# A change to a kernel

A Trainium2 kernel in raw Bass. Each change is traced through the code before it is run; then its result is given, and at the end why.

## The inputs

From the reference program:

~~~python
kernel_name = 'mk_perceiver_d2_seqx_r8_2aa58b'
~~~

The reference program's inputs, by name, type and shape:

~~~text
x: float32 [8, 32, 512]
ctx_4096: float32 [8, 512, 512]
mask_1x1xSxS2_ff0: float32 [1, 1, 32, 512]
L0_xattn_Wq: float32 [512, 4096]
L0_xattn_Wk: float32 [512, 1024]
L0_xattn_Wv: float32 [512, 1024]
L0_xattn_Wo: float32 [4096, 512]
L0_xattn_q_norm_w: float32 [128]
L0_xattn_k_norm_w: float32 [128]
L0_attn_up_w: float32 [128, 512]
L0_attn_gate_w: float32 [128, 512]
L0_attn_local_point: float32 [128]
L0_attn_local_approx_output: float32 [512, 128]
L0_attn_fuse_weight: float32 [512, 128, 6]
L0_attn_discount_factor: float32 [6]
L0_attn_ffn_gate_w: float32 [1248, 512]
L0_attn_ffn_up_w: float32 [1248, 512]
L0_attn_ffn_down_w: float32 [512, 1248]
L0_ffn_w1q: float32 [1376, 128]
L0_ffn_a1: float32 [2, 512]
L0_ffn_b1: float32 [1376, 2]
L0_ffn_w3q: float32 [1376, 128]
L0_ffn_a3: float32 [2, 512]
L0_ffn_b3: float32 [1376, 2]
L0_ffn_w2q: float32 [512, 344]
L0_ffn_a2: float32 [2, 1376]
L0_ffn_b2: float32 [512, 2]
L1_xattn_Wq: float32 [4096, 512]
L1_xattn_Wk: float32 [1024, 512]
L1_xattn_Wv: float32 [1024, 512]
L1_xattn_Wo: float32 [512, 4096]
L1_xattn_q_norm_w: float32 [128]
L1_xattn_k_norm_w: float32 [128]
L1_attn_Wq: float32 [512, 512]
L1_attn_Wk: float32 [128, 512]
L1_attn_Wv: float32 [128, 512]
L1_attn_Wo: float32 [512, 512]
L1_ffn_gate_w: float32 [16, 512]
L1_ffn_w_gate_up: float32 [16, 256, 512]
L1_ffn_w_down: float32 [16, 512, 128]
L1_ffn_shared_w_gate_up: float32 [1024, 512]
L1_ffn_shared_w_down: float32 [512, 512]
~~~

## The kernel

This version passes the check below. Parts that the changes do not touch are left out, as marked.

~~~python
from contextlib import ExitStack
import numpy as np
import concourse.bass as bass
from concourse import mybir
ALU = mybir.AluOpType
ACT = mybir.ActivationFunctionType
AX = mybir.AxisListType
F32 = mybir.dt.float32
F32R = mybir.dt.float32r
P = 128
B, SEQ, D = 8, 32, 512
TOK = B * SEQ
TT = TOK // P
BT = P // SEQ
DC = D // P
CTX = 512
# ... lines 17 to 19 left out
UNIT_H = 4
UNITS = B * KVH // UNIT_H
UW = UNIT_H * HD
# ... lines 23 to 28 left out
def need(eng, sem, value):
    if isinstance(value, int) and value <= 0:
        return
    eng.wait_ge(sem, value)
# ... lines 33 to 36 left out
def as_f32(ap):
    return ap.bitcast(F32)
class Space:
# ... lines 40 to 50 left out
    def twins(self, name, shape):
        if self.region is not None:
            return self.region.twins(name, shape)
        at = self.nc.sbuf_base
        raw = self.sb(name, shape)
# ... lines 56 to 60 left out
        sem = self.nc.alloc_semaphore(f"{self.tag}_{name}")
# ... lines 62 to 73 left out
        self.stage = stage
# ... lines 75 to 115 left out
class KeyValueWeights:
    HALVES = 2
# ... lines 118 to 120 left out
        self.raw, lo = s.twins("wkv_lo", [P, 4, DC * UW])
# ... lines 122 to 126 left out
    def part(self, ap, n):
        at, width = n % self.HALVES, DC * UW // self.HALVES
        return ap[:, self.order[n // self.HALVES], at * width:(at + 1) * width]
    def load(self, sp, i):
        sp.dma_start(self.raw[:, self.order[i], :], self.src[self.order[i]]).then_inc(self.loaded[i], 16)
# ... lines 132 to 135 left out
    def make_lo(self, dve, n):
        dve.wait_ge(self.hi_ready, n + 1)
        self.nc.vector.tensor_tensor(self.part(self.split[1], n), self.part(self.raw, n),
                                     as_f32(self.part(self.split[0], n)), ALU.subtract).then_inc(self.lo_ready, 1)
# ... lines 140 to 148 left out
def is_at(i, value):
    return isinstance(i, int) and i == value
# ... lines 151 to 182 left out
class Context:
# ... lines 184 to 186 left out
        self.raw, lo = s.twins("cT_lo", [P, CT, DC * P])
# ... lines 188 to 200 left out
    def make_lo(self, dve, b, k):
        dve.wait_ge(self.hi_ready, CT * b + k + 1)
        self.nc.vector.tensor_tensor(self.split[1][:, k, :], self.raw[:, k, :],
                                     as_f32(self.split[0][:, k, :]), ALU.subtract).then_inc(self.lo_ready, 1)
    def wait_tile(self, pe, b, k):
        pe.wait_ge(self.lo_ready, CT * b + k + 1)
class OutputWeights:
# ... lines 208 to 218 left out
    def raw(self, n):
# ... lines 220 to 222 left out
    def load(self, sp, n):
        sp.dma_start(self.raw(n), self.src[n]).then_inc(self.loaded[n % self.RING], 16)
# ... lines 225 to 229 left out
    def make_lo(self, dve, i):
        hi, lo = self.tile(i // 2)
        dve.wait_ge(self.hi_ready, i + 1)
        self.nc.vector.tensor_tensor(self.half(lo, i), self.half(self.raw(i // 2), i), as_f32(self.half(hi, i)),
                                     ALU.subtract).then_inc(self.lo_ready, 1)
    def wait_tile(self, pe, n):
        pe.wait_ge(self.lo_ready, 2 * n + 2)
class OutputProjection:
    PARTS = [(n, t) for n in range(4) for t in range(TT)] + [(n, t) for t in range(TT) for n in range(4, 8)]
    RING = 4
    def __init__(self, nc, s, x, oT, wo, context, ybank, ot_ready, v_proj):
        self.nc, self.x, self.oT, self.wo, self.ybank = nc, x, oT, wo, ybank
# ... lines 242 to 245 left out
        self.added = s.sem("y_added")
# ... lines 247 to 260 left out
    def make_lo(self, dve, q):
        dve.wait_ge(self.o_hi, q + 1)
        self.nc.vector.tensor_tensor(self.place(self.split[1], q), self.heads(q),
                                     as_f32(self.place(self.split[0], q)), ALU.subtract).then_inc(self.o_lo, 1)
# ... lines 265 to 274 left out
    def add(self, dve, t):
        dve.wait_ge(self.used, len(self.PARTS) - (TT - 1 - t) * 4)
        self.nc.vector.tensor_tensor(self.x[:, t, :], self.x[:, t, :], self.ybank[t],
                                     ALU.add).then_inc(self.added, 1)
def queries(layer, ctx, banks, ahead=None):
# ... lines 280 to 328 left out
    def place(act, n):
        if n < 0:
            return
        bank = tbank[n % 2][:, :]
# ... lines 333 to 347 left out
    def sync(sp):
# ... lines 349 to 369 left out
        if vl is not None:
            sp.wait_ge(vl_ready, 2 * TT)
            sp.wait_ge(vl_rest, 2 * TT)
            for part in range(2):
                sp.dma_start(g["vlat_dram"][part].rearrange("(t p) n -> p t n", p=P),
                             as_f32(vl[:, part, :, :])).then_inc(vl_stored, 16)
    def gpsimd(pool):
# ... lines 377 to 385 left out
        for n in range(NN):
# ... lines 387 to 393 left out
            nc.gpsimd.tensor_tensor(ms[:, k, :], ss[:, k, :], const[:, 1, :], ALU.add).then_inc(meaned, 1)
# ... lines 395 to 397 left out
    def tensor(pe):
# ... lines 399 to 406 left out
        def project(t, wt, bank, before=None):
# ... lines 408 to 414 left out
        for n in range(N0):
            tile, t = divmod(n, TT)
            def before(c):
# ... lines 418 to 426 left out
            project(t, stream.tile(tile), pbank[n % SLOTS], before).then_inc(projected, 1)
# ... lines 428 to 444 left out
    def scalar(act):
        def first_tile(half):
            stream.make_hi(act, 0, half, projected, TT)
        if ahead:
            lora.scalar(act, mix, first_tile)
        for t in range(TT):
            if first:
                for c in (2 * t, 2 * t + 1):
                    stream.make_first_hi(act, c)
            ln.make_hi(act, t)
        def square(n):
            k = n % SLOTS
            act.wait_ge(projected, n + 1)
            need(act, summed, n - 1)
            nc.scalar.activation(sq[:, k % 2, :], pbank[k][:], ACT.Square, scale=HD ** -0.5).then_inc(squared, 1)
        act.wait_ge(norm_ready, 2)
        for n in range(N0):
            tile, t = divmod(n, TT)
            if t == 0 and tile + 1 < NQ:
                for half in range(2):
                    stream.make_hi(act, tile + 1, half, projected, TT)
            square(n)
            place(act, n - LAG)
            if kv_half(n) is not None:
                kvw.make_hi(act, kv_half(n))
            if tile == NQ - 1 and not NL:
                for k in (2 * t, 2 * t + 1):
                    context.make_hi(act, 0, k)
        for j in range(NL):
            square(N0 + j)
            place(act, N0 + j - LAG)
            kvw.make_hi(act, 2 * kvw.HALVES + j)
        if NL:
            for j in range(2 * TT):
                half, t = divmod(j, TT)
                context.make_hi(act, 0, j)
                act.wait_ge(vl_proj, j + 1)
                if j == 0:
                    act.wait_ge(stream.lo_ready, 2 * (NQ - stream.skip))
                nc.scalar.activation(vl[:, 0, t, half * UW:(half + 1) * UW], pbank[j][:],
                                     ACT.Copy).then_inc(vl_ready, 1)
                if j < LAG:
                    place(act, NN - LAG + j)
        else:
            place(act, NN - LAG)
    def vector(dve):
        def head_norm():
            dve.wait_ge(small_loaded, 16)
            nc.vector.tensor_tensor(nk[:, 2:3], nk[:, 0:1], nk[:, 1:2], ALU.mult).then_inc(norm_ready, 1)
            dve.wait_ge(norm_ready, 1)
            nc.vector.tensor_scalar(nk[:, 3:4], nk[:, 2:3], HD ** -0.5, None,
                                    ALU.mult).then_inc(norm_ready, 1)
        def first_tile(half):
            stream.make_lo(dve, 0, half)
        if ahead:
            lora.vector(dve, mix, head_norm, first_tile)
            lora.add(dve, 0)
            dve.wait_ge(lora.added, 1)
# ... lines 503 to 505 left out
            dve.wait_ge(lora.added, 2)
# ... lines 507 to 526 left out
        def sums(n):
# ... lines 528 to 530 left out
            nc.vector.tensor_reduce(ss[:, k, :], heads(sq[:, k % 2, :]), AX.X,
                                    ALU.add).then_inc(summed, 1)
        def normalise(n):
# ... lines 534 to 538 left out
            nc.vector.tensor_tensor(heads(xn[:, k, :]), heads(pbank[k][:, :]),
                                    rstd[:, k, :].unsqueeze(2).broadcast_to([P, UNIT_H, HD]),
                                    ALU.mult).then_inc(normed, 1)
# ... lines 542 to 558 left out
        if NL:
            for j in range(2 * TT):
# ... lines 561 to 563 left out
                nc.vector.tensor_tensor(vl[:, 1, t, half * UW:(half + 1) * UW], pbank[j][:],
                                        as_f32(vl[:, 0, t, half * UW:(half + 1) * UW]),
                                        ALU.subtract).then_inc(vl_rest, 1)
# ... lines 567 to 579 left out
SD = D // SH
SKW = SKV * SD
SHALF = P // SEQ
# ... lines 583 to 585 left out
class Region:
    def __init__(self, nc, tag, start, end):
        self.nc, self.tag, self.at, self.end = nc, tag, -(-start // 64) * 64, end
# ... lines 589 to 599 left out
    def twins(self, name, shape):
        at = self.at
        return self.sb(name, shape), self.nc.alloc_sbuf_tensor_at(f"{self.tag}_{name}_r", shape, F32R, offset=at)
    def split(self, name, shape):
        at = self.at
        raw = self.sb(name + "_raw", shape)
        return raw, (self.sb(name + "_hi", shape, F32R),
                     self.nc.alloc_sbuf_tensor_at(f"{self.tag}_{name}_lo", shape, F32R, offset=at))
class LayerNormSteps:
# ... lines 609 to 628 left out
    def root(self, pool, t):
        pool.wait_ge(self.eps_added, 1)
        pool.wait_ge(self.mv_done, t + 1)
        self.nc.gpsimd.tensor_scalar(self.rstd[:, t, 0:1], self.mv[:, t, 1:2], EPS_LN, None,
                                     ALU.add).then_inc(self.eps_added, 1)
# ... lines 634 to 636 left out
    def normalise(self, dve, t):
        dve.wait_ge(self.rstd_done, t + 1)
        self.nc.vector.tensor_scalar(self.xn[:, t, :], self.x[:, t, :], self.mv[:, t, 0:1],
                                     self.rstd[:, t, 1:2], ALU.subtract, ALU.mult).then_inc(self.normed, 1)
# ... lines 641 to 648 left out
    def bank(self, t):
        return self.banks[t][:, :].rearrange("p (c k) -> p c k", c=DC)
    def make_hi(self, act, t):
        act.wait_ge(self.transposed, t + 1)
        self.nc.scalar.activation(self.part(0, t), self.bank(t), ACT.Copy).then_inc(self.hi_ready, 1)
    def make_lo(self, dve, t):
        dve.wait_ge(self.hi_ready, t + 1)
        self.nc.vector.tensor_tensor(self.part(1, t), self.bank(t), as_f32(self.part(0, t)),
                                     ALU.subtract).then_inc(self.lo_ready, 1)
class SelfAttention:
    NG = BT * SKV
    QK = D + SKW
    def __init__(self, nc, s, g, a, spare, early, late, banks):
# ... lines 662 to 701 left out
        self.y_done, self.added = s.sem("s_y_done"), s.sem("s_added")
# ... lines 703 to 712 left out
    def place_values(self, sp):
        for t in range(TT):
# ... lines 715 to 719 left out
            for f in range(2):
                for h in range(SHALF):
                    at = (f * SHALF + h) * SD
# ... lines 723 to 730 left out
    def kv_split_lo(self, dve):
        dve.wait_ge(self.kv_hi, 1)
        self.nc.vector.tensor_tensor(self.wkv[1][:], self.kv_raw[:], as_f32(self.wkv[0][:]),
                                     ALU.subtract).then_inc(self.kv_lo, 1)
    def half(self, ap, i):
        return ap[:, i * DC * D // 2:(i + 1) * DC * D // 2]
    def wide_hi(self, act, n):
        i = n % 2
        raw, pair, loaded = (self.q_raw, self.wq, self.q_loaded) if n < 2 else (self.o_raw, self.wo, self.o_loaded)
        act.wait_ge(loaded, 16)
        self.nc.scalar.activation(self.half(pair[0], i), self.half(raw, i), ACT.Copy).then_inc(self.qo_hi, 1)
    def wide_lo(self, dve, n):
        i = n % 2
        raw, pair = (self.q_raw, self.wq) if n < 2 else (self.o_raw, self.wo)
        dve.wait_ge(self.qo_hi, n + 1)
        self.nc.vector.tensor_tensor(self.half(pair[1], i), self.half(raw, i), as_f32(self.half(pair[0], i)),
                                     ALU.subtract).then_inc(self.qo_lo, 1)
# ... lines 748 to 753 left out
    def tensor(self, pe):
        nc, ln = self.nc, self.ln
        def product(t, w, n, at, chunks=range(DC)):
# ... lines 757 to 796 left out
        def turn_p(g):
            t, i = g // 2, g % 2
            pe.wait_ge(self.e_done, g + 1)
            for j in range(BT):
                at = (i * BT + j) * SHALF
# ... lines 802 to 852 left out
    def ybank(self, t):
# ... lines 854 to 857 left out
    def scalar(self, act, after):
        nc = self.nc
        def copy_v(t):
            act.wait_ge(self.proj, t + 1)
            nc.scalar.activation(self.v[:, t, :], self.wide[t][:, D + SKW:D + 2 * SKW], ACT.Copy).then_inc(self.v_read, 1)
        def place_q(t):
            act.wait_ge(self.qk_tr, t + 1)
            nc.scalar.activation(self.qT[:, t, :, :, :],
                                 self.first[t][:, :].rearrange("p (r b n) -> p b r n", r=SREP, b=BT),
                                 ACT.Copy).then_inc(self.q_read, 1)
        def exponential(g):
            act.wait_ge(self.e_in, g + 1)
            half = self.groups(self.p, g)
            nc.scalar.activation(half, half, ACT.Exp, scale=SD ** -0.5).then_inc(self.e_done, 1)
        def place_p(g):
            t, i = g // 2, g % 2
            act.wait_ge(self.p_tr, g + 1)
            nc.scalar.activation(self.pT[:, t, i * BT:(i + 1) * BT, :],
                                 (self.first, self.second)[t][i][:, :].rearrange("p (i n) -> p i n", i=BT),
                                 ACT.Copy).then_inc(self.pt_read, 1)
        def copy_o(t):
            act.wait_ge(self.o_done, 2 * t + 2)
            nc.scalar.activation(self.oraw[:, t, :], self.wide[t][:, 0:D], ACT.Copy).then_inc(self.o_read, 1)
        def o_hi(t):
            act.wait_ge(self.o_ready, t + 1)
            nc.scalar.activation(self.oT[0][:, t, :, :], self.o[:, t, :, :], ACT.Copy).then_inc(self.o_hi, 1)
        copy_v(0)
        self.ln.make_hi(act, 1)
        after.first_hi(act)
        place_q(0)
        copy_v(1)
        place_q(1)
        exponential(0)
        place_p(0)
        exponential(1)
        place_p(1)
        exponential(2)
        exponential(3)
        copy_o(0)
        place_p(2)
        place_p(3)
        o_hi(0)
        copy_o(1)
        o_hi(1)
    def vector(self, dve, after):
# ... lines 903 to 914 left out
        def rope_sum(t):
            nc.vector.tensor_tensor(self.qk[:, t, :, :], source(t), table(0, 0, SD), ALU.mult).then_inc(self.turned, 1)
            dve.wait_ge(self.turned, t + 1)
            nc.vector.tensor_tensor(self.qk[:, t, :, :], self.qk[:, t, :, :], self.rot[:, t, :, :],
                                    ALU.add).then_inc(self.roped, 1)
        def key_blocks(t):
            dve.wait_ge(self.qk_tr, t + 1)
            nc.vector.tensor_tensor(
                self.kT[:, t, :, :, :],
                self.second[t][:, 0:P].rearrange("p (b n) -> p b n", b=BT).unsqueeze(2).broadcast_to([P, BT, SKV, SEQ]),
                self.blocks[:, :].unsqueeze(1).unsqueeze(3).broadcast_to([P, BT, SKV, SEQ]), ALU.mult).then_inc(self.k_read, 1)
        def shifted(g):
# ... lines 927 to 931 left out
            nc.vector.tensor_tensor(self.groups(self.p, g), scores,
                                    self.groups(self.mx, g).unsqueeze(2).broadcast_to([P, self.NG // 2, SEQ]),
                                    ALU.subtract).then_inc(self.e_in, 1)
        def sums(t):
            dve.wait_ge(self.e_done, 2 * t + 2)
            nc.vector.tensor_reduce(self.sm[:, t, :], self.p[:, t, :, :], AX.X, ALU.add).then_inc(self.summed, 1)
# ... lines 938 to 944 left out
        def normalised(t):
# ... lines 946 to 949 left out
            nc.vector.tensor_tensor(self.o[:, t, :, :].rearrange("p r (b n) -> p r b n", b=BT),
                                    by_repeat(self.wide[t][:, D:2 * D]), by_repeat(self.oraw[:, t, :]),
                                    ALU.mult).then_inc(self.o_ready, 1)
        def o_rest(t):
            dve.wait_ge(self.o_hi, t + 1)
            nc.vector.tensor_tensor(self.oT[1][:, t, :, :], self.o[:, t, :, :], as_f32(self.oT[0][:, t, :, :]),
                                    ALU.subtract).then_inc(self.o_lo, 1)
# ... lines 957 to 979 left out
    def add(self, dve, t):
        dve.wait_ge(self.y_done, t + 1)
        self.nc.vector.tensor_tensor(self.x[:, t, :], self.x[:, t, :], self.ybank(t)[:, :],
                                     ALU.add).then_inc(self.added, 1)
def attend(layer, ctx, banks, border, follow=None, then=None):
# ... lines 985 to 1044 left out
    after = None
    if follow is not None:
        spare = layer.spare
        after = SelfAttention(nc, s, g, follow, spare,
                              Region(nc, "s", start, layer.zone[1]), Region(nc, "s", kvw.start, kvw.end),
                              {"first": (vbank, ktbank), "second": kbank, "wide": (sbank, pobanks)})
# ... lines 1051 to 1122 left out
    def gpsimd(pool):
        def step(b, hf):
            _, _, u = parts(b, hf)
            opening = is_at(b, 0) and hf == 0
            at = 2 if opening else 0
# ... lines 1128 to 1130 left out
            for k in range(CT):
# ... lines 1132 to 1141 left out
                nc.gpsimd.tensor_tensor(ms[:, k % 2, :], ss[:, k % 2, :], const[:, 1, :],
                                        ALU.add).then_inc(k_mean, 1)
# ... lines 1144 to 1146 left out
                if k == at:
                    nc.gpsimd.tensor_tensor(flat(q[1]), mine, as_f32(flat(q[0])),
                                            ALU.subtract).then_inc(q_lo, 1)
                    if tail:
                        latent_keys(b, hf, u)
        def latent_keys(b, hf, u):
# ... lines 1153 to 1158 left out
            nc.gpsimd.tensor_tensor(kT[1][:, hf, :, CTX:KEYS], own, as_f32(kT[0][:, hf, :, CTX:KEYS]),
                                    ALU.subtract).then_inc(kl_lo, 1)
# ... lines 1161 to 1284 left out
    def scalar(act):
# ... lines 1286 to 1303 left out
        def tail_heads(a, k, bank):
# ... lines 1305 to 1308 left out
            for row in range(2):
                nc.scalar.activation(pTs[row * ROWS:(row + 1) * ROWS, k % 2, :],
                                     bank[0:SEQ, TAIL_T:TAIL_T + P], ACT.Copy).then_inc(pt_tail, 1)
# ... lines 1312 to 1369 left out
    def vector(dve):
        def lo_of_k(n, kb, kk):
            dve.wait_ge(kt_hi, n + 1)
            nc.vector.tensor_tensor(kT[1][:, kb, :, kk * P:(kk + 1) * P],
                                    ktbank[:, :].rearrange("p (h n) -> p h n", h=UNIT_H),
                                    as_f32(kT[0][:, kb, :, kk * P:(kk + 1) * P]),
                                    ALU.subtract).then_inc(kt_lo, 1)
# ... lines 1377 to 1379 left out
        def maximum(a, k, bank):
# ... lines 1381 to 1383 left out
            else:
                nc.vector.tensor_tensor_reduce(
                    out=sm[:, k % 2, :], in0=bank[:, 0:CTX], in1=mask[:], scale=-1.0, scalar=3.4e38,
                    op0=ALU.add, op1=ALU.min, accum_out=nmax[:, k:k + 1]).then_inc(m_done, 1)
# ... lines 1388 to 1398 left out
        def ot_place(a, b, hf, kk, bank):
            dve.wait_ge(o_done, a + 1)
            nc.vector.tensor_copy(
                qT[:, bass.ds(b, 1), (hf * UNIT_H + kk) * GROUP:(hf * UNIT_H + kk + 1) * GROUP, :]
                .rearrange("p b h q -> p (b h q)"),
                bank[:, 0:P]).then_inc(ot_ready, 1)
        def step(b, hf):
            attends, lags, u = parts(b, hf)
            for k in range(CT):
# ... lines 1408 to 1415 left out
                nc.vector.tensor_reduce(ss[:, k % 2, :],
                                        sq[:, :].rearrange("p (h d) -> p h d", h=UNIT_H),
                                        AX.X, ALU.add).then_inc(k_summed, 1)
# ... lines 1419 to 1430 left out
                need(dve, kt_done, n - 1)
                nc.vector.tensor_tensor(
# ... lines 1433 to 1435 left out
                    ALU.mult).then_inc(k_normed, 1)
# ... lines 1437 to 1444 left out
                if is_at(b, 0) and hf == 0 and k < LATE:
                    kvw.make_lo(dve, EARLY + k)
                if hf == 1 and k > 0 and not is_at(b, B - 1):
                    context.make_lo(dve, b + 1, k - 1)
                if hf == 0 and k == 0 and not is_at(b, 0):
# ... lines 1450 to 1457 left out
        def finish():
# ... lines 1459 to 1482 left out
            out.add(dve, 0)
            if then:
                dve.wait_ge(out.added, 1)
# ... lines 1486 to 1489 left out
            if after is not None:
                dve.wait_ge(out.added, 1)
# ... lines 1492 to 1495 left out
            out.add(dve, 1)
            dve.wait_ge(out.added, TT)
# ... lines 1498 to 1502 left out
class GatedTiles:
    RING = 4
    GU = 2 * DC * P
    WIDTH = GU + D
    def __init__(self, nc, s, xT, homes, gubank, ybank):
        self.nc, self.xT, self.gubank, self.ybank = nc, xT, gubank, ybank
        self.stage = homes["stage"].sb("stage", [P, self.RING, self.WIDTH])
        self.gu = homes["gu"].pair("gu", [P, 2, self.GU])
        self.dn = homes["dn"].pair("dn", [P, 2, D])
        self.sg = homes["act"].sb("sg", [P, 2, TOK])
        self.a = homes["act"].sb("a", [P, 2, TOK])
        self.raw = homes["act"].sb("raw", [P, TOK])
# ... lines 1515 to 1518 left out
        self.dn_hi_sem = s.sem("dn_hi")
        self.dn_lo_sem = s.sem("dn_lo")
        self.gu_done_sem = s.sem("gu_done")
        self.silu_done_sem = s.sem("silu_done")
        self.a_raw_sem = s.sem("a_raw")
        self.a_done_sem = s.sem("a_done")
        self.act_hi_sem = s.sem("act_hi")
        self.act_lo_sem = s.sem("act_lo")
        self.down_done_sem = s.sem("down_done")
    def load(self, sp, src, f, k):
        need(sp, self.dn_lo_sem, f - self.RING + 1)
        sp.dma_start(self.stage[:, k, :], src).then_inc(self.loaded[k], 16)
    def gu_hi(self, act, f, i, k):
        act.wait_ge(self.loaded[k], i * 16 + 16)
        need(act, self.gu_done_sem, f - 1)
        self.nc.scalar.activation(self.gu[0][:, k % 2, :], self.stage[:, k, :self.GU],
                                  ACT.Copy).then_inc(self.gu_hi_sem, 1)
    def gu_lo(self, dve, f, k):
        dve.wait_ge(self.gu_hi_sem, f + 1)
        self.nc.vector.tensor_tensor(self.gu[1][:, k % 2, :], self.stage[:, k, :self.GU],
                                     as_f32(self.gu[0][:, k % 2, :]), ALU.subtract).then_inc(self.gu_lo_sem, 1)
    def scalar(self, act, f, i, k, last, ahead=False):
        nc, h = self.nc, k % 2
        if not last and not ahead:
            self.gu_hi(act, f + 1, i + (k + 1) // self.RING, (k + 1) % self.RING)
        act.wait_ge(self.gu_done_sem, f + 1)
        need(act, self.a_done_sem, f - 1)
        nc.scalar.activation(self.sg[:, h, :], self.gubank[h][:, 0:TOK], ACT.Silu).then_inc(self.silu_done_sem, 1)
        need(act, self.down_done_sem, f - 1)
        nc.scalar.activation(self.dn[0][:, h, :], self.stage[:, k, self.GU:], ACT.Copy).then_inc(self.dn_hi_sem, 1)
        act.wait_ge(self.a_done_sem, f + 1)
        nc.scalar.activation(self.act[0][:, h, :], self.a[:, h, :], ACT.Copy).then_inc(self.act_hi_sem, 1)
    def vector(self, dve, f, k, last, combine=None, ahead=False):
        nc, h = self.nc, k % 2
        if not last and not ahead:
            self.gu_lo(dve, f + 1, (k + 1) % self.RING)
        dve.wait_ge(self.silu_done_sem, f + 1)
        need(dve, self.act_hi_sem, f - 1)
        if combine is None:
            nc.vector.tensor_tensor(self.a[:, h, :], self.sg[:, h, :], self.gubank[h][:, TOK:2 * TOK],
                                    ALU.mult).then_inc(self.a_done_sem, 1)
        else:
            bank, sem, value, before = combine
            nc.vector.tensor_tensor(self.raw[:], self.sg[:, h, :], self.gubank[h][:, TOK:2 * TOK],
                                    ALU.mult).then_inc(self.a_raw_sem, 1)
            dve.wait_ge(sem, value)
            dve.wait_ge(self.a_raw_sem, before + 1)
            nc.vector.tensor_tensor(self.a[:, h, :], self.raw[:], bank, ALU.mult).then_inc(self.a_done_sem, 1)
        dve.wait_ge(self.dn_hi_sem, f + 1)
        nc.vector.tensor_tensor(self.dn[1][:, h, :], self.stage[:, k, self.GU:], as_f32(self.dn[0][:, h, :]),
                                ALU.subtract).then_inc(self.dn_lo_sem, 1)
# ... lines 1570 to 1575 stand in the diff
        pe.wait_ge(self.gu_lo_sem, f + 1)
        need(pe, self.a_done_sem, f - 1)
        for part in range(2):
            for c in range(DC):
                at = (part * DC + c) * P
                last = mm3(nc, self.gubank[h][:, part * TOK + lo:part * TOK + hi],
                           tuple(w[:, h, at:at + P] for w in self.gu),
                           tuple(v[:, c, lo:hi] for v in self.xT), c == 0, c == DC - 1)
            if part == 0 and between is not None:
                between()
        if half != 0:
            last.then_inc(self.gu_done_sem, 1)
    def down(self, pe, f, k, start, stop, first_half=None):
        nc, h = self.nc, k % 2
# ... lines 1590 to 1595 stand in the diff
                last.then_inc(first_half, 1)
        last.then_inc(self.down_done_sem, 1)
def split_tile(nc, act=None, dve=None, dst=None, src=None, hi_done=None, lo_done=None):
    if act is not None:
        nc.scalar.activation(dst[0], src, ACT.Copy).then_inc(hi_done, 1)
    else:
        nc.vector.tensor_tensor(dst[1], src, as_f32(dst[0]), ALU.subtract).then_inc(lo_done, 1)
class Mixer:
    NT = TAYLOR + 1
    def __init__(self, nc, s, g, a, early, late, banks):
        self.nc, self.s, self.x, self.a = nc, s, g["x"], a
        self.NF = a["mix_ffn"].shape[0]
        NT = self.NT
        assert NT <= self.NF - 2
        self.G = GatedTiles(nc, s, None, {"stage": early, "gu": early, "dn": late, "act": late},
                            banks["gate"], banks["y"])
        self.prepare = early.start, early.at
        self.praw, pw_lo = early.twins("pw_lo", [P, 2 * DC * P])
        self.pw = early.sb("pw_hi", [P, 2 * DC * P], F32R), pw_lo
        self.G.xT = early.pair("xT", [P, DC, TOK])
# ... lines 1616 to 1634 left out
        self.t_done, self.added = s.sem("t_done"), s.sem("added")
    def orders_at(self, f):
        i = f - (self.NF - 4)
        return range(i * self.NT // 4, (i + 1) * self.NT // 4)
    def load_first(self, sp):
        a, G = self.a, self.G
# ... lines 1641 to 1645 left out
    def sync(self, sp):
        a, G = self.a, self.G
        sp.dma_start(self.traw[:], a["mix_out"]).then_inc(self.t_loaded, 16)
        for f in range(G.RING, self.NF):
# ... lines 1650 to 1652 left out
        G, nc = self.G, self.nc
# ... lines 1654 to 1661 left out
    def early_lo(self, dve, i):
        if i == 2:
            dve.wait_ge(self.pw_hi, 1)
            self.nc.vector.tensor_tensor(self.pw[1][:], self.praw[:], as_f32(self.pw[0][:]),
                                         ALU.subtract).then_inc(self.pw_lo, 1)
# ... lines 1667 to 1676 left out
    def polynomial(self, pool):
# ... lines 1678 to 1687 left out
        chain(nc.gpsimd.tensor_tensor(keep[:, 2, :], keep[:, 0, :], keep[:, 1, :], ALU.mult))
        before = term[:, 0, :]
        for m in range(1, TAYLOR + 1):
            chain(nc.gpsimd.tensor_tensor(power[:, m - 1, :], before, self.delta[:], ALU.mult))
            before = power[:, m - 1, :]
            if m > TAYLOR_MIN:
                chain(nc.gpsimd.tensor_tensor(keep[:, m % 2, :], before, keep[:, 2, :], ALU.mult))
                before = keep[:, m % 2, :]
            last = nc.gpsimd.tensor_scalar(term[:, m, :], before, self.factor[:, m - 1:m], None, ALU.mult)
        last.then_inc(self.terms_done, 1)
    def tensor(self, pe):
        nc, G, ln, NF, NT = self.nc, self.G, self.ln, self.NF, self.NT
        def project(t):
            pe.wait_ge(ln.lo_ready, t + 1)
            pe.wait_ge(self.pw_lo, 1)
            for part in range(2):
                for c in range(DC):
                    at = (part * DC + c) * P
                    to = part * TOK + t * P
                    last = mm3(nc, self.mbank[:, to:to + P], tuple(w[:, at:at + P] for w in self.pw),
# ... lines 1708 to 1714 left out
        for f in range(NF):
# ... lines 1716 to 1719 left out
        G.down(pe, NF - 1, (NF - 1) % G.RING, False, False)
        pe.wait_ge(self.term_lo, NT)
        pe.wait_ge(self.tw_lo, NT)
        for t in range(TT):
            for m in range(NT):
                last = mm3(nc, G.ybank[t][:, :], tuple(v[:, m, t * P:(t + 1) * P] for v in self.terms),
                           tuple(w[:, m, :] for w in self.tw), False, m == NT - 1)
            last.then_inc(self.t_done, 1)
    def scalar(self, act):
        nc, G, ln, NF, NT = self.nc, self.G, self.ln, self.NF, self.NT
        for t in range(TT):
            ln.make_hi(act, t)
        act.wait_ge(self.m_proj, 1)
        nc.scalar.activation(self.term[:, 0, :], self.mbank[:, TOK:2 * TOK], ACT.Copy).then_inc(self.m_read, 1)
        for f in range(NF):
            G.scalar(act, f, f // G.RING, f % G.RING, f == NF - 1, f == 0)
            if f == 1:
                act.wait_ge(self.t_loaded, 16)
            if 1 <= f <= NT:
                nc.scalar.activation(self.tw[0][:, f - 1, :], self.traw[:, f - 1, :], ACT.Copy).then_inc(self.tw_hi, 1)
            if f == NF - 4:
                act.wait_ge(self.terms_done, 1)
            if f >= NF - 4:
                for m in self.orders_at(f):
                    nc.scalar.activation(self.terms[0][:, m, :], self.term[:, m, :], ACT.Copy).then_inc(self.term_hi, 1)
    def vector(self, dve):
        nc, G, ln, NF, NT = self.nc, self.G, self.ln, self.NF, self.NT
        ln.moments(dve, 1)
        ln.normalise(dve, 1)
        ln.make_lo(dve, 1)
        dve.wait_ge(self.m_read, 1)
        nc.vector.tensor_scalar(self.delta[:], self.mbank[:, 0:TOK], self.point[:, 0:1], None,
                                ALU.subtract).then_inc(self.m_read, 1)
        for f in range(NF):
            G.vector(dve, f, f % G.RING, f == NF - 1, None, f == 0)
            if 1 <= f <= NT:
                dve.wait_ge(self.tw_hi, f)
                nc.vector.tensor_tensor(self.tw[1][:, f - 1, :], self.traw[:, f - 1, :],
                                        as_f32(self.tw[0][:, f - 1, :]), ALU.subtract).then_inc(self.tw_lo, 1)
            if f >= NF - 4:
                for m in self.orders_at(f):
                    dve.wait_ge(self.term_hi, m + 1)
                    nc.vector.tensor_tensor(self.terms[1][:, m, :], self.term[:, m, :],
                                            as_f32(self.terms[0][:, m, :]), ALU.subtract).then_inc(self.term_lo, 1)
    def add(self, dve, t):
        dve.wait_ge(self.t_done, t + 1)
        self.nc.vector.tensor_tensor(self.x[:, t, :], self.x[:, t, :], self.G.ybank[t][:, :],
                                     ALU.add).then_inc(self.added, 1)
# ... lines 1768 to 1773 left out
class Lora:
# ... lines 1775 to 1777 left out
    def __init__(self, nc, s, g, a, early, prepare, late, rest, banks):
# ... lines 1779 to 1792 left out
        self.sg = late.sb("sg", [P, 2, TOK])
# ... lines 1794 to 1800 left out
        self.gubank, self.lbank, self.sbank, self.ybank = banks["gate"], banks["low"], banks["sum"], banks["y"]
# ... lines 1802 to 1814 left out
        self.y_done, self.added = s.sem("y_done"), s.sem("added")
# ... lines 1816 to 1826 left out
    def gpsimd(self, pool, mix):
        nc, hs, hid = self.nc, self.hs, self.hid
        pool.wait_ge(mix.G.dn_lo_sem, mix.NF)
# ... lines 1830 to 1833 left out
        for m in range(LORA_M):
            for r in range(1, LORA_REP):
# ... lines 1836 to 1839 left out
                nc.gpsimd.tensor_tensor(hs[:, m, :], hid[:, f - 1, :] if r == 1 else hs[:, m, :],
                                        hid[:, f, :], ALU.add).then_inc(self.hs_added, 1)
    def tensor(self, pe):
# ... lines 1843 to 1848 left out
        def low_in(t):
            pe.wait_ge(ln.lo_ready, t + 1)
            pe.wait_ge(self.a_lo, 1)
            at = TOK + t * P
# ... lines 1853 to 1911 left out
    def scalar(self, act, mix, next_tile):
        nc, third = self.nc, self.third
        act.wait_ge(self.early_loaded, 48)
        act.wait_ge(mix.G.gu_done_sem, mix.NF)
        act.wait_ge(mix.G.dn_lo_sem, mix.NF)
        nc.scalar.activation(self.aw[0][:], self.araw[:], ACT.Copy).then_inc(self.a_hi, 1)
        for m in range(LORA_M):
            nc.scalar.activation(third(self.gw[0], m), third(self.graw, m), ACT.Copy).then_inc(self.g_hi, 1)
            nc.scalar.activation(third(self.bs, m), third(self.braw, m), ACT.Copy).then_inc(self.b_hi, 1)
        act.wait_ge(self.d_loaded, 16)
        nc.scalar.activation(self.dw[0][:], self.draw[:], ACT.Copy).then_inc(self.d_hi, 1)
        act.wait_ge(self.small_loaded, 32)
        nc.scalar.activation(self.b2s[:], self.b2raw[:], ACT.Copy).then_inc(self.b2_hi, 1)
        for t in range(TT):
            self.ln.make_hi(act, t)
        act.wait_ge(self.xs_sum, TT)
        nc.scalar.activation(self.xsT[0][:], self.sbank[:, 0:TOK], ACT.Copy).then_inc(self.xs_hi, 1)
        act.wait_ge(self.la_done, TT)
        nc.scalar.activation(self.las[0:2 * QUAD, :], self.lbank[0:2 * QUAD, TOK:2 * TOK], ACT.Copy,
                             scale=0.5).then_inc(self.la_hi, 1)
        def split_sum(m):
            act.wait_ge(self.hs_added, (m + 1) * self.ADDS)
            nc.scalar.activation(self.hss[0][:, m, :], self.hs[:, m, :], ACT.Copy).then_inc(self.hs_hi, 1)
        for f in range(LORA_F):
            act.wait_ge(self.gu_done, f + 1)
            need(act, self.hid_done, f - 1)
            nc.scalar.activation(self.sg[:, f % 2, :], self.gubank[f % 2][:, 0:TOK], ACT.Silu).then_inc(self.silu_done, 1)
            if f >= LORA_REP and f % LORA_REP == 1:
                split_sum(f // LORA_REP - 1)
            if f in (6, 8):
                next_tile(f // 2 - 3)
        act.wait_ge(self.l2_done, 1)
        act.wait_ge(self.l2_zero, 1)
        for i in range(2):
            nc.scalar.activation(self.l2s[i * QUAD:i * QUAD + LORA_R, :], self.lbank[0:LORA_R, 0:TOK], ACT.Copy,
                                 scale=0.5).then_inc(self.l2_hi, 1)
        split_sum(LORA_M - 1)
    def vector(self, dve, mix, head_norm, next_tile):
        nc, third, ln = self.nc, self.third, self.ln
        def gate_rest(m):
            dve.wait_ge(self.g_hi, m + 1)
            nc.vector.tensor_tensor(third(self.gw[1], m), third(self.graw, m), as_f32(third(self.gw[0], m)),
                                    ALU.subtract).then_inc(self.g_lo, 1)
        def low_out_rest(m):
            lo = self.bs[QUAD:2 * QUAD]
            dve.wait_ge(self.b_hi, m + 1)
            nc.vector.tensor_tensor(third(lo, m), third(self.braw[QUAD:2 * QUAD], m), third(as_f32(lo), m),
                                    ALU.subtract).then_inc(self.b_lo, 1)
        def sum_rest(m):
            dve.wait_ge(self.hs_hi, m + 1)
            nc.vector.tensor_tensor(self.hss[1][:, m, :], self.hs[:, m, :], as_f32(self.hss[0][:, m, :]),
                                    ALU.subtract).then_inc(self.hs_lo, 1)
        dve.wait_ge(self.a_hi, 1)
        nc.vector.tensor_tensor(self.aw[1][:], self.araw[:], as_f32(self.aw[0][:]), ALU.subtract).then_inc(self.a_lo, 1)
# ... lines 1966 to 1968 left out
        mix.add(dve, 0)
        dve.wait_ge(mix.added, 1)
# ... lines 1971 to 1973 left out
        mix.add(dve, 1)
        dve.wait_ge(mix.added, 2)
# ... lines 1976 to 1979 left out
        nc.vector.tensor_tensor(self.dw[1][:], self.draw[:], as_f32(self.dw[0][:]), ALU.subtract).then_inc(self.d_lo, 1)
        ln.make_lo(dve, 1)
        dve.wait_ge(self.xs_hi, 1)
        nc.vector.tensor_tensor(self.xsT[1][:], self.sbank[:, 0:TOK], as_f32(self.xsT[0][:]),
                                ALU.subtract).then_inc(self.xs_lo, 1)
        lo = self.b2s[QUAD:2 * QUAD]
        dve.wait_ge(self.b2_hi, 1)
        nc.vector.tensor_tensor(lo, self.b2raw[QUAD:2 * QUAD], as_f32(lo), ALU.subtract).then_inc(self.b2_lo, 1)
        dve.wait_ge(self.la_hi, 1)
        nc.vector.scalar_tensor_tensor(out=self.las[2 * QUAD:3 * QUAD, :], in0=self.lbank[0:QUAD, TOK:2 * TOK],
                                       scalar=0.5, in1=as_f32(self.las[0:QUAD, :]), op0=ALU.mult,
                                       op1=ALU.subtract).then_inc(self.la_lo, 1)
        low_out_rest(2)
        for f in range(LORA_F):
            dve.wait_ge(self.silu_done, f + 1)
            nc.vector.tensor_tensor(self.hid[:, f, :], self.sg[:, f % 2, :], self.gubank[f % 2][:, TOK:2 * TOK],
                                    ALU.mult).then_inc(self.hid_done, 1)
# ... lines 1997 to 2003 left out
        nc.vector.scalar_tensor_tensor(out=self.l2s[2 * QUAD:2 * QUAD + LORA_R, :], in0=self.lbank[0:LORA_R, 0:TOK],
                                       scalar=0.5, in1=as_f32(self.l2s[0:LORA_R, :]), op0=ALU.mult,
                                       op1=ALU.subtract).then_inc(self.l2_lo, 1)
        sum_rest(LORA_M - 1)
    def add(self, dve, t):
        dve.wait_ge(self.y_done, t + 1)
        self.nc.vector.tensor_tensor(self.x[:, t, :], self.x[:, t, :], self.ybank[t][:, :],
                                     ALU.add).then_inc(self.added, 1)
EXPERTS = 16
SHARED_T = 4
# ... lines 2014 to 2017 left out
class Experts:
    E = EXPERTS
    NF = SHARED_T + EXPERTS
    LO = 32
    ROWS = LO + EXPERTS
    def __init__(self, nc, s, g, a, spare, queries, context, early, late, banks):
        E = self.E
        self.nc, self.x, self.ident, self.a = nc, g["x"], g["ident"], a
        assert SHARED_T == GatedTiles.RING and self.NF % GatedTiles.RING == 0
# ... lines 2027 to 2032 left out
        self.G = GatedTiles(nc, s, queries.pair("xT", [P, DC, TOK]),
                            {"stage": queries, "gu": context, "dn": early, "act": late}, banks["gate"], banks["y"])
# ... lines 2035 to 2056 left out
        self.y_first, self.added, self.stored = s.sem("y_first"), s.sem("added"), s.sem("stored")
# ... lines 2058 to 2066 left out
            sp.dma_start(self.mine[row:row + E, :], a["ident"][0:E, 0:E]).then_inc(self.r_loaded, 16)
    def load(self, sp, f, k):
        self.G.load(sp, self.a["e_w"][bass.ds(f, 1), :, :].rearrange("a p n -> p (a n)"), f, k)
    def load_rest(self, sp):
        G = self.G
        for k in range(2, G.RING):
            self.load(sp, k, k)
        def step(i):
            for k in range(G.RING):
                self.load(sp, G.RING * i + k, k)
        with sp.Fori(1, self.NF // G.RING) as i:
            step(i)
# ... lines 2079 to 2086 stand in the diff
        act.wait_ge(self.constant_set, 2)
        self.nc.scalar.activation(self.ones[:], self.ones_raw[:], ACT.Copy).then_inc(self.rounded, 1)
        self.G.gu_hi(act, 0, 0, 0)
    def first_lo(self, dve):
        dve.wait_ge(self.rounded, 1)
        self.nc.vector.tensor_tensor(self.rw[1][:], self.rraw[:], as_f32(self.rw[0][:]), ALU.subtract).then_inc(self.r_lo, 1)
        self.G.gu_lo(dve, 0, 0)
    def gpsimd(self, pool, self_y):
        pool.wait_ge(self_y, 1)
        self.nc.gpsimd.memset(self.combT[:].bitcast(F32), 0.0).then_inc(self.constant_set, 1)
        self.ln.power(pool)
        for t in range(TT):
            self.ln.root(pool, t)
    def tensor(self, pe):
        nc, G, E, ln = self.nc, self.G, self.E, self.ln
# ... lines 2102 to 2106 left out
        def step(i):
            for k in range(G.RING):
                f = G.RING * i + k
                if not is_at(i, 0):
# ... lines 2111 to 2113 left out
                    pe.wait_ge(G.a_done_sem, f - 1)
# ... lines 2115 to 2118 left out
                if is_at(f, G.RING - 2):
# ... lines 2120 to 2123 left out
                if not is_at(f, 0):
                    G.down(pe, f - 1, (k - 1) % G.RING, is_at(f, 1), False)
# ... lines 2126 to 2138 left out
        router(1)
        pe.wait_ge(self.rounded, 2)
        peeled(pe, self.NF // G.RING, step)
        G.down(pe, self.NF - 1, (self.NF - 1) % G.RING, False, True, self.y_first)
    def scalar(self, act):
        nc, G, E = self.nc, self.G, self.E
        def exponentials():
            act.wait_ge(self.nmx_done, 1)
            for t in range(TT):
                nc.scalar.activation(self.pe[:, t, :], self.rbank[:, t * E:(t + 1) * E], ACT.Exp,
                                     bias=self.nmx[:, t:t + 1], accum_out=self.tot[:, t:t + 1]).then_inc(self.exp_done, 1)
# ... lines 2150 to 2156 stand in the diff
        exponentials()
        peeled(act, self.NF // G.RING, step)
    def vector(self, dve, attention):
        nc, G, E, ln = self.nc, self.G, self.E, self.ln
        links = [0]
        def link(ins):
            ins.then_inc(self.chain, 1)
            links[0] += 1
            dve.wait_ge(self.chain, links[0])
        def wide(ap):
            return ap.unsqueeze(2).broadcast_to([P, TT, E])
# ... lines 2168 to 2173 left out
        def probabilities():
            dve.wait_ge(self.exp_done, TT)
            link(nc.vector.reciprocal(self.inv[:], self.tot[:]))
            link(nc.vector.tensor_tensor(prob[:], self.pe[:], wide(self.inv[:, :]), ALU.mult))
        def choose(r, left):
            link(nc.vector.tensor_reduce(best[:, r, :], left[:], AX.X, ALU.max))
            link(nc.vector.tensor_tensor(tmp[:], left[:], wide(best[:, r, :]), ALU.is_equal))
            link(nc.vector.tensor_tensor(tmp[:], tmp[:], ranks, ALU.mult))
            link(nc.vector.tensor_reduce(top[:], tmp[:], AX.X, ALU.max))
            link(nc.vector.tensor_tensor(hot[:, r, :, :], tmp[:], wide(top[:, :]), ALU.is_equal))
        def weigh():
            link(nc.vector.tensor_tensor(top[:], best[:, 0, :], best[:, 1, :], ALU.add))
            link(nc.vector.reciprocal(top[:], top[:]))
            link(nc.vector.tensor_tensor(hot[:, 0, :, :], hot[:, 0, :, :], wide(best[:, 0, :]), ALU.mult))
            link(nc.vector.tensor_tensor(hot[:, 1, :, :], hot[:, 1, :, :], wide(best[:, 1, :]), ALU.mult))
            link(nc.vector.tensor_tensor(tmp[:], hot[:, 0, :, :], hot[:, 1, :, :], ALU.add))
            nc.vector.tensor_tensor(self.comb[:], tmp[:], wide(top[:, :]), ALU.mult).then_inc(self.comb_done, 1)
        def route(f):
            if f == 0:
                link(nc.vector.tensor_scalar(tmp[:], hot[:, 0, :, :], -2.0, None, ALU.mult))
                link(nc.vector.tensor_tensor(self.rest[:], prob[:], tmp[:], ALU.add))
# ... lines 2195 to 2197 left out
        def stack_weights():
# ... lines 2199 to 2202 left out
            nc.vector.tensor_tensor(self.combT[self.LO:self.ROWS, :], self.rbank[0:E, 0:TOK],
                                    as_f32(self.combT[0:E, :]), ALU.subtract).then_inc(self.comb_read, 1)
            dve.wait_ge(self.comb_read, 2)
        def spread(i):
            four = bass.ds(G.RING * i, G.RING)
            nc.vector.tensor_tensor(self.diag[:, four, :],
                                    as_f32(self.combT[:, :]).unsqueeze(1).broadcast_to([self.ROWS, G.RING, TOK]),
                                    self.mine[:, four].unsqueeze(2).broadcast_to([self.ROWS, G.RING, TOK]),
                                    ALU.mult).then_inc(self.diag_done, 1)
        def step(i):
            for k in range(G.RING):
                f = G.RING * i + k
                e = f - SHARED_T
                combine = None if is_at(i, 0) else (self.cbank[k % 2][:, 0:TOK], self.cast_done, e + 1, e)
# ... lines 2217 to 2223 stand in the diff
                    spread(i)
        attention.add(dve, 0)
        dve.wait_ge(attention.added, 1)
        ln.moments(dve, 0)
        ln.normalise(dve, 0)
        attention.add(dve, 1)
        dve.wait_ge(attention.added, 2)
        ln.moments(dve, 1)
        ln.make_lo(dve, 0)
        ln.normalise(dve, 1)
        ln.make_lo(dve, 1)
        shifts()
        G.gu_lo(dve, 1, 1)
        probabilities()
        choose(0, prob)
        peeled(dve, self.NF // G.RING, step)
# ... lines 2240 to 2246 stand in the diff
        x = s.sb("x", [P, TT, D])
        ident = s.sb("ident", [P, P])
        stage, stage_r = s.twins("stage", [P, 2, UNIT_H * (CTX + SEQ)])
        v_dram = nc.dram_tensor("s_v_dram", (TT, P, SKW), F32).ap()
        vlat_lo = nc.dram_tensor("vlat_lo_dram", (TOK, 2 * UW), F32).ap()
        g = {"x": x, "ident": ident, "stage": stage[:, :, 0:DC * UW], "stage_r": stage_r[:, :, 0:DC * UW],
             "stage_all": stage_r, "vlat_dram": (a["vlat_dram"], vlat_lo), "v_dram": v_dram, "a": a}
        L0 = {"wkv": a["l0_wkv"], "wq": a["l0_wq"], "wo": a["l0_wo"], "norm": a["l0_norm"], "ctx": a["ctx"], "mask": None,
              "first": True}
        L1 = {"wkv": a["l1_wkv"], "wq": a["l1_wq"], "wo": a["l1_wo"], "norm": a["l1_norm"], "ctx": a["ctx"], "mask": a["mask"],
              "first": False}
        k, v, kt, sb, po = (s.ps(name, n) for name, n in (("kbanks", 2), ("vbank", 1), ("ktbank", 1), ("sbank", 2),
                                                          ("pobanks", 2)))
        def bank(pair, i):
            return pair[:, i * 512:(i + 1) * 512]
        attention = {"k": k, "v": v, "kt": kt, "s": sb, "po": po}
        slots = [v, kt, bank(sb, 0), bank(sb, 1)]
        turn = [bank(po, i) for i in range(2)]
        y = [bank(k, i) for i in range(2)]
# ... lines 2266 to 2353 left out
def lay_out_rest(i, o):
    def tile_gud(gate, up, down):
# ... lines 2356 to 2360 left out
        out[:n, GatedTiles.GU:] = down.T
# ... lines 2362 to 2385 left out
    for at in (0, QUAD):
        la[:, at:at + LORA_R] = i["L0_ffn_a1"].T
        la[:, at + LORA_R:at + 2 * LORA_R] = i["L0_ffn_a3"].T
# ... lines 2389 to 2403 left out
    sg, su = np.split(i["L1_ffn_shared_w_gate_up"], 2)
    sd = i["L1_ffn_shared_w_down"]
    tiles = [tile_gud(sg[k:k + P], su[k:k + P], sd[:, k:k + P]) for k in range(0, SHARED_T * P, P)]
# ... lines 2407 to 2447 left out
~~~

## The check

Each version is built for the chip and then run in the instruction-level simulator with its race detector on. The run must end, and the outputs must be finite and agree with the reference within bounds. A version can fail by a data race, a semaphore race, a deadlock, NaN or inf, wrong values, a read of memory that it has not written, or a refusal by the build. The simulator fills memory that was never written with NaN and refuses most reads of bytes that still belong to an earlier tile. The race detector takes semaphore waits and drains, with what follows from them, as order. Queue order serves between TensorE's matmuls and transposes, except in the row-tile case below; on another engine it does not order a compute instruction's write after an earlier compute instruction's read, whatever the distance. It also counts as data races, when nothing orders them, two engines on one PSUM bank and 32-partition quadrant, reads included; two matmuls from different row tiles of one tiling mode into one bank and quadrant; and two Pool instructions in which different Q7 cores both read or both write the same 16 partitions, the cores being counted from each operand's start partition. A wait on an engine's compute instruction covers its earlier compute instructions. Most reads of SBUF or PSUM bytes last written under another tensor's name are refused, padding included.

## Change 1, to the kernel above

~~~diff
--- before.py
+++ after.py
@@ -1570,6 +1570,37 @@
         dve.wait_ge(self.act_hi_sem, f + 1)
         nc.vector.tensor_tensor(self.act[1][:, h, :], self.a[:, h, :], as_f32(self.act[0][:, h, :]),
                                 ALU.subtract).then_inc(self.act_lo_sem, 1)
+    def scalar_end(self, act, f, k):
+        nc, h = self.nc, k % 2
+        need(act, self.down_done_sem, f - 1)
+        nc.scalar.activation(self.dn[0][:, h, :], self.stage[:, k, self.GU:], ACT.Copy).then_inc(self.dn_hi_sem, 1)
+        act.wait_ge(self.gu_done_sem, f + 1)
+        need(act, self.a_done_sem, f - 1)
+        nc.scalar.activation(self.sg[:, h, :], self.gubank[h][:, 0:TOK], ACT.Silu).then_inc(self.silu_done_sem, 1)
+        for t in range(TT):
+            at = slice(t * P, (t + 1) * P)
+            act.wait_ge(self.a_done_sem, f + 1 + t)
+            nc.scalar.activation(self.act[0][:, h, at], self.a[:, h, at], ACT.Copy).then_inc(self.act_hi_sem, 1)
+    def vector_end(self, dve, f, k, combine):
+        nc, h = self.nc, k % 2
+        bank, sem, value, before = combine
+        dve.wait_ge(self.dn_hi_sem, f + 1)
+        nc.vector.tensor_tensor(self.dn[1][:, h, :], self.stage[:, k, self.GU:], as_f32(self.dn[0][:, h, :]),
+                                ALU.subtract).then_inc(self.dn_lo_sem, 1)
+        dve.wait_ge(self.act_hi_sem, f - 1)
+        dve.wait_ge(self.silu_done_sem, f + 1)
+        nc.vector.tensor_tensor(self.raw[:], self.sg[:, h, :], self.gubank[h][:, TOK:2 * TOK],
+                                ALU.mult).then_inc(self.a_raw_sem, 1)
+        dve.wait_ge(sem, value)
+        dve.wait_ge(self.a_raw_sem, before + 1)
+        for t in range(TT):
+            at = slice(t * P, (t + 1) * P)
+            nc.vector.tensor_tensor(self.a[:, h, at], self.raw[:, at], bank[:, at], ALU.mult).then_inc(self.a_done_sem, 1)
+        for t in range(TT):
+            at = slice(t * P, (t + 1) * P)
+            dve.wait_ge(self.act_hi_sem, f + 1 + t)
+            nc.vector.tensor_tensor(self.act[1][:, h, at], self.a[:, h, at], as_f32(self.act[0][:, h, at]),
+                                    ALU.subtract).then_inc(self.act_lo_sem, 1)
     def gate_up(self, pe, f, k, half=None, between=None):
         nc, h = self.nc, k % 2
         lo, hi = (0, TOK) if half is None else (half * P, (half + 1) * P)
@@ -1590,6 +1621,8 @@
         pe.wait_ge(self.act_lo_sem, f + 1)
         pe.wait_ge(self.dn_lo_sem, f + 1)
         for t in range(TT):
+            if t and first_half is not None:
+                pe.wait_ge(self.act_lo_sem, f + 1 + t)
             last = mm3(nc, self.ybank[t][:, :], tuple(v[:, h, t * P:(t + 1) * P] for v in self.act),
                        tuple(w[:, h, :] for w in self.dn), start, stop)
             if t == 0 and first_half is not None:
@@ -2079,8 +2112,13 @@
     def store(self, sp):
         for t in range(TT):
             sp.wait_ge(self.added, t + 1)
-            sp.dma_start(self.a["out"][t * P:(t + 1) * P, :], self.x[:, t, :]).then_inc(self.stored, 16)
-        sp.wait_ge(self.stored, 16 * TT)
+            cols = self.columns(t)
+            sp.dma_start(self.a["out"][t * P:(t + 1) * P, cols], self.x[:, t, cols]).then_inc(self.stored, 16)
+        sp.wait_ge(self.added, TT + 1)
+        sp.dma_start(self.a["out"][P:TOK, D // 2:D], self.x[:, 1, D // 2:D]).then_inc(self.stored, 16)
+        sp.wait_ge(self.stored, 16 * (TT + 1))
+    def columns(self, t):
+        return slice(0, D // 2) if t == TT - 1 else slice(0, D)
     def first_hi(self, act):
         act.wait_ge(self.r_loaded, 64)
         self.nc.scalar.activation(self.rw[0][:], self.rraw[:], ACT.Copy).then_inc(self.rounded, 1)
@@ -2150,7 +2188,10 @@
         def step(i):
             for k in range(G.RING):
                 f = G.RING * i + k
-                G.scalar(act, f, i, k, is_at(f, self.NF - 1), is_at(f, 0))
+                if is_at(f, self.NF - 1):
+                    G.scalar_end(act, f, k)
+                else:
+                    G.scalar(act, f, i, k, False, is_at(f, 0))
         G.gu_hi(act, 1, 0, 1)
         for t in range(TT):
             self.ln.make_hi(act, t)
@@ -2217,7 +2258,10 @@
                 if is_at(f, G.RING - 1):
                     stack_weights()
                     spread(0)
-                G.vector(dve, f, k, is_at(f, self.NF - 1), combine, is_at(f, 0))
+                if is_at(f, self.NF - 1):
+                    G.vector_end(dve, f, k, combine)
+                else:
+                    G.vector(dve, f, k, False, combine, is_at(f, 0))
                 if is_at(i, 0):
                     route(f)
                 if k == 1 and not is_at(i, 0) and not is_at(i, self.NF // G.RING - 1):
@@ -2240,7 +2284,9 @@
         dve.wait_ge(self.y_first, 1)
         nc.vector.tensor_tensor(self.x[:, 0, :], self.x[:, 0, :], G.ybank[0][:, :], ALU.add).then_inc(self.added, 1)
         dve.wait_ge(G.down_done_sem, self.NF)
-        nc.vector.tensor_tensor(self.x[:, 1, :], self.x[:, 1, :], G.ybank[1][:, :], ALU.add).then_inc(self.added, 1)
+        for cols in (slice(0, D // 2), slice(D // 2, D)):
+            nc.vector.tensor_tensor(self.x[:, 1, cols], self.x[:, 1, cols], G.ybank[1][:, cols],
+                                    ALU.add).then_inc(self.added, 1)
 def build_program(nc, **a):
     with ExitStack() as ctx:
         s = Space(nc, ctx, "g")
~~~

### Trace

1. The diff, hunk by hunk.
- `GatedTiles` gains `scalar_end` and `vector_end`: these touch `dn`, `sg`, `a`, `raw`, `act`, `stage`, `gubank[h]`, and the combine bank, and increment the semaphores `dn_hi`, `dn_lo`, `silu_done`, `a_raw`, `a_done`, `act_hi`, `act_lo`.
- `down` gains a wait on `act_lo_sem` at `f + 1 + t` for t = 1 when `first_half` is given.
- `store` sends the second half of x in two column pieces; `columns` is new.
- `Experts.scalar` and `Experts.vector` choose the `_end` form at f = NF - 1.
- The final add for t = 1 becomes two 256-column adds, each incrementing `added`.

2. Constants. TOK = 256, P = 128, TT = 2, D = 512, NF = 4 + 16 = 20, RING = 4. The last tile is f = 19, k = 3, h = 1, i = 4. `peeled(act, self.NF // G.RING, step)` runs 5 trips; its body is left out. `is_at(f, 19)` is true only when f is a Python int, so the last trip must be peeled for the branch to fire. The old code used `is_at(f, self.NF - 1)` as `last`, where a miss would emit gu_hi for tile 20, whose load never comes. `is_at(i, self.NF // G.RING - 1)` in `vector` needs an integer 4 too. The last trip is therefore an integer trip, and the branch fires on both engines.

3. ScalarE at f = 19. Before it, tile 18 ran `G.scalar(..., False, False)`, which issues `gu_hi` for tile 19. `scalar_end` issues none, matching last = True. Order: wait down_done >= 18, dn_hi becomes 20; wait gu_done >= 20, a_done >= 18, Silu makes silu_done 20; then for t = 0 wait a_done >= 20, act_hi 20; t = 1 wait a_done >= 21, act_hi 21.
Is `stage[:, 3, GU:]` loaded? gu_hi for tile 19 waited `loaded[3]`, on the same engine, earlier; the one DMA fills the whole WIDTH. That closes the read.
dn[0] slot 1 was last read by down of tile 17; down_done >= 18 covers it. dn[0] slot 1 was also read by VectorE's dn_lo of tile 17, which the PE waited for as dn_lo >= 18 before down 17, so the same wait covers it.

4. VectorE at f = 19. It waits dn_hi >= 20 and writes dn[1][:, 1]. Is the old reader, down of tile 17, finished? dn_hi 20 came after ScalarE's down_done >= 18, so that order carries over. It then waits act_hi >= 18 and silu_done >= 20.
`raw` is rewritten: the reader was the tile 18 multiply into `a` on the same engine. Queue order does not order this write after an earlier read on VectorE. What wait covers it? The tile 18 multiply incremented a_done to 19; ScalarE waited a_done >= 19 before its act_hi of tile 18, and dn_hi 20 is issued after that on ScalarE. VectorE waits dn_hi >= 20 (and silu_done >= 20), so the multiply is ordered before. Closed.
`sg` slot 1: ScalarE waits a_done >= 18. Reader of sg at tile 17 is the a_raw multiply, and the tile 17 `a` multiply followed its a_raw wait. Closed.

5. `combine` gives `(self.cbank[k % 2][:, 0:TOK], self.cast_done, e + 1, e)` with e = 15. VectorE waits cast_done >= 16, then a_raw >= 16: expert tiles 4..19 give 16 a_raw increments. Each half reads `raw[:, at]` and `bank[:, at]`, at = 0:128 or 128:256. bank is a 2-D [P, 256] slice, so the slicing is legal. One PSUM input per multiply, the other in SBUF; `a` is an SBUF output.
a_done becomes 20, then 21. Can ScalarE's t = 0 wait, a_done >= 20, be met by anything else? Nothing else increments a_done, and both increments are VectorE's, in order. `a` slot 1 was last read by act hi of tile 17 (act_hi >= 18 waited) and by VectorE's act lo of tile 17. Is that last read ordered before the new write? act_lo 18 was waited by the PE in down 17, which yielded down_done 18, which ScalarE waited before dn_hi 20. Closed.

6. The act writes. act[0] slot 1: reader down 17, covered by the down_done wait earlier on ScalarE. act[1] slot 1: VectorE waits act_hi >= 20, later than the down_done wait. Lo half t = 0 reads columns 0:128 while ScalarE may be writing columns 128:256 of act[0]; the bytes are disjoint. ScalarE's t = 1 read of `a` runs beside VectorE's read of `a`; both only read. act_lo becomes 20, then 21.

7. Could the PE use the combine bank or gate banks at this time? gubank[1] of tile 19 is complete by gu_done 20, and no tile 20 follows. Down writes ybank. cbank's own bank is in left-out lines, but tile 19's cast waits come before it and after gate_up 19 nothing of the PE's remaining work but down 18 and down 19 follows, which write only ybank. The old code ran the combine multiply before down 19; in the new code down's t = 0 part can start after act_lo >= 20, at which time all VectorE multiplies have been issued earlier and the act_lo wait covers earlier VectorE instructions. Closed.

8. Down. `G.down(pe, self.NF - 1, ..., False, True, self.y_first)` is the only call with `first_half` given on the printed lines. It waits act_lo >= 20 and dn_lo >= 20, runs t = 0, increments y_first, then waits act_lo >= 21 for t = 1. The lo pieces match columns 0:128 and 128:256. The hi half for t = 1 precedes act_hi 21, which VectorE waited before that lo. Other users of a_done, act_hi: `pe.wait_ge(G.a_done_sem, f - 1)` thresholds at most 19 or so, before the extras. No wait later counts on exactly 20.

9. Deadlock check. ScalarE's dn copy now precedes gu_done: its wait down_done >= 18 needs PE's down 17, issued during tile 18's step, before gate_up 19 or down 18. The PE needs act_lo 18 for it, which VectorE issued in tile 17. PE down 18 needs act_lo 19 and dn_lo 19, from tile 18. No loop. VectorE waits cast_done 16 after dn_lo 20; the cast producer is in left-out lines, ScalarE or otherwise. If ScalarE casts inside `step`, no printed line of the branch drops it. cast_done's increments are on lines outside the diff, and `scalar` at lines 2150 to 2156 shows no cast, so another engine (the PE, by its chain) makes it from `rounded`/`diag_done`, unaltered by the branch.

10. Final adds. x[:, 0] after y_first 1: ybank[0] bank is no longer written, since down's t = 1 goes to ybank[1]. The two column adds follow down_done >= 20. Both touch disjoint columns of x and read one bank on one engine. added: 1, 2, 3.
Store: t = 0 waits 1, sends 512 columns; t = 1 has `columns(1)` = 0:256 and waits 2; then waits 3, sends rows 128:256, columns 256:512, and waits stored >= 48. Three DMAs of 16 make 48, and only the full total is waited.

11. The riskiest new access is VectorE's rewrite of `raw` and dn[1], closed by `dve.wait_ge(self.dn_hi_sem, f + 1)`, and down's t = 1 read, closed by `pe.wait_ge(self.act_lo_sem, f + 1 + t)`. No fault is found on the printed lines, so the forecast is a pass; the left-out cast and `peeled` bodies are the remaining doubt.

Verdict before the run: it passes the check (chance of passing: 88 in 100).

### Result

The version passed the check. It also gave the right result on a Trainium2 chip.

## Why change 1 passed

A near version failed with a data race:

~~~text
PsumBankConflict: PSUM bank conflict (core 0): DVE READ(g_pobanks) and the earlier Activation READ(g_pobanks) both use PSUM bank 7, partitions 0-31, and nothing orders them: the earlier instruction is Activation instruction #1225 and engine DVE is only synchronized with Activation instructions through #1224.
Prior Instruction I-8370 : ACT Activation out=[dt.float32@e_sg_729_set+384:[[512, 128], [1, 128]]] in=[dt.float32@g_pobanks_set+640:[[1024, 128], [1, 128]], 0, 1, 0] func=ActivationFunctionType.Silu  update:S[e_silu_done]++1
[cut]
~~~

From that version to this one:

~~~diff
--- before.py
+++ after.py
@@ -1577,7 +1577,5 @@
         act.wait_ge(self.gu_done_sem, f + 1)
         need(act, self.a_done_sem, f - 1)
-        for t in range(TT):
-            at = slice(t * P, (t + 1) * P)
-            nc.scalar.activation(self.sg[:, h, at], self.gubank[h][:, at], ACT.Silu).then_inc(self.silu_done_sem, 1)
+        nc.scalar.activation(self.sg[:, h, :], self.gubank[h][:, 0:TOK], ACT.Silu).then_inc(self.silu_done_sem, 1)
         for t in range(TT):
             at = slice(t * P, (t + 1) * P)
@@ -1591,11 +1589,11 @@
                                 ALU.subtract).then_inc(self.dn_lo_sem, 1)
         dve.wait_ge(self.act_hi_sem, f - 1)
+        dve.wait_ge(self.silu_done_sem, f + 1)
+        nc.vector.tensor_tensor(self.raw[:], self.sg[:, h, :], self.gubank[h][:, TOK:2 * TOK],
+                                ALU.mult).then_inc(self.a_raw_sem, 1)
+        dve.wait_ge(sem, value)
+        dve.wait_ge(self.a_raw_sem, before + 1)
         for t in range(TT):
             at = slice(t * P, (t + 1) * P)
-            dve.wait_ge(self.silu_done_sem, f + 1 + t)
-            nc.vector.tensor_tensor(self.raw[:, at], self.sg[:, h, at], self.gubank[h][:, TOK + t * P:TOK + (t + 1) * P],
-                                    ALU.mult).then_inc(self.a_raw_sem, 1)
-            dve.wait_ge(sem, value)
-            dve.wait_ge(self.a_raw_sem, before + 1 + t)
             nc.vector.tensor_tensor(self.a[:, h, at], self.raw[:, at], bank[:, at], ALU.mult).then_inc(self.a_done_sem, 1)
         for t in range(TT):
~~~

The easiest place to break was the PSUM bank that ScalarE's Silu and VectorE's multiply both read in the last tile, f = 19, h = 1. Silu reads `self.gubank[h][:, 0:TOK]` and the multiply reads `self.gubank[h][:, TOK:2 * TOK]`: different columns of one 512-column bank.

The near version split Silu in two and let VectorE go on after `self.silu_done_sem, f + 1 + t`. At t = 0 that wait, 20, is met by the first half alone. The message says the same: VectorE was synchronized with Activation only through #1224, while #1225 was a Silu half reading `g_pobanks_set+640`. 640 = 512 + 128 is the second bank, columns 128 to 255, so t = 1. The VectorE instruction is cut off; likely it is the t = 0 multiply.

Here one Silu makes the single increment to 20, and `dve.wait_ge(self.silu_done_sem, f + 1)` stands before the one `raw` multiply, so all of Silu's bank reads are over. The later split halves on ScalarE read `self.a` and write `self.act[0]`, both in SBUF, so the split `bank[:, at]` multiplies meet no ScalarE PSUM read there.

The rule comes from the check and the message: two engines on one bank and quadrant, reads included. The Trainium skill's PSUM page agrees that ScalarE and VectorE reads collide even at disjoint columns.

The trace in hindsight. The forecast was right, but the risk that the near version shows was not examined as such. Step 4 lists the wait "silu_done >= 20", and step 7 considers the gate bank only against the PE; no step asks whether Silu and VectorE's multiply read one PSUM bank together. Step 11 ranks the rewrites of `raw` and `dn[1]` and the t = 1 down read as riskiest.

Step 8's "at most 19 or so" is loose: the printed PE threshold at f = 19 is `f - 1`, 18.

Step 2 on `peeled`, step 7 on the cast waits and step 9 on which engine produces `cast_done` rested on left-out lines. The pass settles that this combination builds, ends and shows no race in the check.

To carry over. When a ScalarE PSUM read is split so that VectorE can start earlier on the same bank and quadrant, check that every piece is ordered against VectorE's accesses there, for example by a VectorE wait that covers the last piece before its first access, even where the columns differ.
